# A change to a kernel

A Trainium2 kernel in Tile. Each change is traced through the code before it is run; then its result is given, and at the end why.

## The inputs

From the reference program:

~~~python
kernel_name = 'mk_seq_preln_d1_jaxref_r8_09df77'
_drawn_inputs = setup_inputs
def setup_inputs(seed: int=0):
    np.random.seed(seed)
    _w = jnp.asarray
    def _L0_attn_setup():
        import jax, jax.numpy as jnp
        import numpy as np
        HIDDEN = 512
        HEADS = 32
        D_K = HIDDEN // HEADS
        key = jax.random.key(seed)
        ks = jax.random.split(key, 5)
        scale = 1.0 / np.sqrt(HIDDEN)
        x = jax.random.normal(ks[0], (2, 256, HIDDEN), dtype=jnp.float32)
        w_q = jax.random.uniform(ks[1], (HIDDEN, HIDDEN), jnp.float32, -scale, scale)
        w_k = jax.random.uniform(ks[2], (HIDDEN, HIDDEN), jnp.float32, -scale, scale)
        w_v = jax.random.uniform(ks[3], (HIDDEN, HIDDEN), jnp.float32, -scale, scale)
        w_o = jax.random.uniform(ks[4], (HIDDEN, HIDDEN), jnp.float32, -scale, scale)
        return {'x': x, 'w_q': w_q, 'w_k': w_k, 'w_v': w_v, 'w_o': w_o}
    _L0_attn_in = _L0_attn_setup()
    def _L0_ffn_setup():
        import jax, jax.numpy as jnp
        import numpy as np
        import math
        SQRT7 = math.sqrt(7.0)
        EPS = 1e-05
        def int4_quant(x):
            beta = jnp.mean(jnp.abs(x), axis=-1, keepdims=True)
            x_q = jnp.clip(jnp.round(x * SQRT7 / (beta + EPS)), -8, 7)
            return x_q * (beta * SQRT7) / SQRT7
        def int8_quant(x):
            gamma = jnp.max(jnp.abs(x), axis=-1, keepdims=True)
            x_q = jnp.clip(jnp.round(x * 127.0 / (gamma + EPS)), -128, 127)
            return x_q * gamma / 127.0
        def bitlinear(x, w, scale):
            w_mean = jnp.mean(jnp.abs(w))
            w_q = jnp.clip(jnp.round(w / (w_mean + EPS)), -1.0, 1.0)
            w_eff = w_q * w_mean * scale
            return jnp.einsum('...i,oi->...o', x, w_eff)
        key = jax.random.key(seed)
        ks = jax.random.split(key, 4)
        H, I = (512, 1376)
        B, S = (2, 256)
        x = jax.random.normal(ks[0], (B, S, H), dtype=jnp.float32)
        w_gate = jax.random.uniform(ks[1], (I, H), jnp.float32, -1.0, 1.0) / np.sqrt(H)
        w_up = jax.random.uniform(ks[2], (I, H), jnp.float32, -1.0, 1.0) / np.sqrt(H)
        w_down = jax.random.uniform(ks[3], (H, I), jnp.float32, -1.0, 1.0) / np.sqrt(I)
        ones = jnp.ones((1,), jnp.float32)
        return {'x': x, 'w_gate': w_gate, 'w_up': w_up, 'w_down': w_down, 's_gate': ones, 's_up': ones, 's_down': ones}
    _L0_ffn_in = _L0_ffn_setup()
    _d = {'L0_attn_x': _L0_attn_in['x'], 'L0_attn_w_q': _L0_attn_in['w_q'], 'L0_attn_w_k': _L0_attn_in['w_k'], 'L0_attn_w_v': _L0_attn_in['w_v'], 'L0_attn_w_o': _L0_attn_in['w_o'], 'L0_ffn_w_gate': _L0_ffn_in['w_gate'], 'L0_ffn_w_up': _L0_ffn_in['w_up'], 'L0_ffn_w_down': _L0_ffn_in['w_down'], 'L0_ffn_s_gate': _L0_ffn_in['s_gate'], 'L0_ffn_s_up': _L0_ffn_in['s_up'], 'L0_ffn_s_down': _L0_ffn_in['s_down']}
    _x0 = _d['L0_attn_x']
    _d['L0_attn_x'] = jax.random.normal(jax.random.fold_in(jax.random.key(seed), 1), (2, 1024, 512), dtype=_x0.dtype)
    del _x0
    return _d
def setup_inputs(seed=0):
    import zlib
    import numpy as np
    out = dict(_drawn_inputs(seed))
    spreads = {}
    factors = {}
    for name, (base, spread) in spreads.items():
        noise = np.random.default_rng([zlib.crc32(name.encode()), seed]).standard_normal(out[name].shape)
        drawn = base * np.exp(spread * noise) if base else spread * noise
        out[name] = jnp.asarray(drawn.astype(out[name].dtype))
    for name, factor in factors.items():
        out[name] = (out[name] * factor).astype(out[name].dtype)
    return out
~~~

## The kernel

This version passes the check below. Parts that the changes do not touch are left out, as marked.

~~~python
import math
from collections import deque
from contextlib import ExitStack
import concourse.bass as bass
import concourse.tile as tile
from concourse import mybir
from concourse._compat import with_exitstack
from concourse.masks import make_identity
F32 = mybir.dt.float32
F32R = mybir.dt.float32r
BF16 = mybir.dt.bfloat16
FP8 = mybir.dt.float8e4
I32 = mybir.dt.int32
AF = mybir.ActivationFunctionType
ALU = mybir.AluOpType
AX = mybir.AxisListType
PSUM = bass.MemoryType.PSUM
DRAM = bass.MemoryType.DRAM
P = 128
SQRT7 = math.sqrt(7.0)
EPS = 1e-5
MAGIC = 1.5 * 2.0**23
RSQRT_SEED = 0x5F3759DF
SWAP16 = list(range(16, 32)) + list(range(16))
class Fillers:
    URGENT = 16
    WIDTH = {"proj": 4, "norm": 2, "ffn": 10, "back": 99}
    def __init__(self):
        self.now = self.slot = 0
        self.tasks = {kind: [] for kind in self.WIDTH}
        self.done = set()
        self.scores = 0
        self.held = []
        self.kind = "o"
    def add(self, name, gen, after=(), kind="proj", due=1e9):
        self.tasks[kind].append(
            {
                "name": name, "gen": gen, "after": set(after), "wake": 0, "take": False, "kind": "",
                "short": False, "due": due, "list": kind, "begun": False,
            }
        )
        self.tasks[kind].sort(key=lambda t: t["due"])
    def _bank(self):
        self.held = [x for x in self.held if x[1] is None or x[1] > self.now]
        kinds = [k for k, _ in self.held]
        if "o" not in kinds:
            return "o"
        return "s" if kinds.count("s") < self.scores else ""
    def _ready(self, task):
        if task["wake"] > self.now or not task["after"] <= self.done:
            return False
        return not task["take"] or self._bank()
    def _step(self, task):
        task["begun"] = True
        if task["take"]:
# ... lines 56 to 76 left out
    def _candidates(self):
        proj, norm, ffn = (self.tasks[k][: self.WIDTH[k]] for k in ("proj", "norm", "ffn"))
        urgent = [t for t in proj if t["due"] - self.slot < self.URGENT]
        return urgent + norm + ffn + proj[len(urgent) :]
    def urgent(self):
        return any(t["due"] - self.slot < self.URGENT for t in self.tasks["proj"])
    def left(self):
        return any(self.tasks.values())
    def _back(self):
        for task in list(self.tasks["back"]):
            if self._ready(task):
                self._step(task)
        for kind in ("proj", "norm"):
            for task in self.tasks[kind][: self.WIDTH[kind]]:
                if not task["begun"] and self._ready(task):
                    self._step(task)
    def run(self, budget, short=False):
        self._back()
        while budget > 0:
            task = next((t for t in self._candidates() if self._ready(t) and t["short"] >= short), None)
            if task is None:
                break
            budget -= self._step(task)
        self.now += 1
        return budget
    def turn(self):
        self._back()
        for task in self._candidates():
            while task in self.tasks[task["list"]] and self._ready(task):
                if self._step(task):
                    break
        self.now += 1
    def ensure(self, *names):
        start = self.now
        while not set(names) <= self.done:
            self.run(1e9)
            assert self.now - start < 400, names
@with_exitstack
# ... lines 115 to 129 left out
):
    nc = tc.nc
    ctx.enter_context(tc.manual_schedule())
    B, S, H = x.shape
    I = wgT.shape[1]
    NT = S // P
    KC = H // P
    NG = H // P
    QB = 512
    NQ = S // QB
    TQ = QB // P
    FC = (I + P - 1) // P
    SCALE = 0.25
    LEAD = 2
    const = ctx.enter_context(tc.tile_pool(name="const", bufs=1))
    sb = ctx.enter_context(tc.tile_pool(name="sb", bufs=1))
    sp = ctx.enter_context(tc.tile_pool(name="sp", bufs=3))
    dram = ctx.enter_context(tc.tile_pool(name="dram", bufs=1, space=DRAM))
    ps_s = ctx.enter_context(tc.tile_pool(name="ps_s", bufs=3, space=PSUM))
    ps_a = ctx.enter_context(tc.tile_pool(name="ps_a", bufs=1, space=PSUM))
    ps_o = ctx.enter_context(tc.tile_pool(name="ps_o", bufs=1, space=PSUM))
    fill = Fillers()
    eye = sb.tile([P, 512], F32, tag="tmp", name="eye", bufs=3)[:, :P]
    make_identity(nc, eye)
    identb = const.tile([P, P], BF16, name="identb")
    nc.vector.tensor_copy(identb, eye)
    identr = const.tile([P, P], F32R, name="identr")
    nc.vector.tensor_copy(identr, eye)
    ident = identr.bitcast(F32)
    onesr = const.tile([P, P], F32R, name="onesr")
# ... lines 160 to 162 left out
    lowrow = const.tile([P, 1], F32, name="lowrow")
# ... lines 164 to 166 left out
    second = const.tile([P, 1], I32, name="second")
# ... lines 168 to 170 left out
    negmagic = const.tile([P, 1], F32, name="negmagic")
    nc.vector.memset(negmagic, -MAGIC)
    mcols = [const.tile([P, TQ, P], F32R, name=f"mcols{k}") for k in range(2)]
    vst = [const.tile([P, 2, 4, 4, 32], F32, name=f"vst{k}") for k in range(1)]
# ... lines 175 to 180 left out
    wscale = [const.tile([P, 1], F32, name=f"wscale{m}") for m in range(3)]
    wg = const.tile([P, KC, I], FP8, name="wg")
    wu = const.tile([P, KC, I], FP8, name="wu")
    wd = const.tile([P, FC, H], FP8, name="wd")
    def wide(name):
        return sb.tile([P, 512], F32, tag="wide", name=name, bufs=2)
    def scores_psum(name):
        return ps_s.tile([P, 2, QB], F32, tag="s", name=name)
    def spare(name, dtype=F32, cols=512):
        if fill.kind == "s":
            return ps_s.tile([P, 2 * cols], dtype, tag="s", name=name)[:, :cols]
        return ps_o.tile([P, cols], dtype, tag="o", name=name)
    def inverse_root(dst, var, k, name):
        a = sp.tile([P, k], F32, tag="ra", name=f"ra_{name}")
        t = sp.tile([P, k], F32, tag="rt", name=f"rt_{name}")
        y = sp.tile([P, k], F32, tag="ry", name=f"ry_{name}")
        nc.vector.tensor_scalar(a, var, EPS, None, ALU.add)
        nc.vector.tensor_scalar(
            t.bitcast(I32), a.bitcast(I32), 1, None, ALU.logical_shift_right
        )
        nc.vector.tensor_scalar(
            y.bitcast(I32), t.bitcast(I32), -1, RSQRT_SEED, ALU.mult, ALU.add
        )
        for i in range(3):
            nc.vector.tensor_tensor(t, y, y, ALU.mult)
            nc.vector.scalar_tensor_tensor(t, t, -0.5, a, ALU.mult, ALU.mult)
            nc.vector.scalar_tensor_tensor(dst if i == 2 else y, t, 1.5, y, ALU.add, ALU.mult)
    xnT = {}
    def norm_inputs(b, half, fast, need=()):
        tiles = range(4 * half, 4 * half + 4)
        xs = {}
        for t in tiles:
            xs[t] = sb.tile([P, H], F32, tag="x", name=f"x_{b}_{t}", bufs=4)
            nc.sync.dma_start(xs[t], x[b, t * P : (t + 1) * P, :])
        yield ("gap", 4)
        mv = sp.tile([P, 4, 2], F32, tag="mv1", name=f"mv1_{b}_{half}")
        for i, t in enumerate(tiles):
            st = sp.tile([P, 6], F32, tag="bn", name=f"bn1_{b}_{t}")
# ... lines 219 to 221 left out
        r = sp.tile([P, 4], F32, tag="rstd1", name=f"rstd1_{b}_{half}")
# ... lines 223 to 225 left out
        xnT[b, half] = sb.tile([P, KC, QB], F32, tag=f"xnT{half}", name=f"xnT{b}_{half}")
# ... lines 227 to 241 left out
    qD = {
        (b, g, h): dram.tile([2, 8 * 32, QB], F32, name=f"qD_{b}_{g}_{h}")
# ... lines 244 to 247 left out
    kD = {(b, g): dram.tile([8 * 32, S], F32, name=f"kD_{b}_{g}") for b in range(B) for g in range(NG)}
    vD = {
        (b, g, s): dram.tile([P, NT, P], F32, name=f"vD_{b}_{g}_{s}")
# ... lines 251 to 254 left out
    wt = {}
    def done(names):
        while not set(names) <= fill.done:
            yield ("gap", 1)
    def proj_weights(ap, g, name):
        w = sb.tile([P, KC, P], F32, tag="w", name=name, bufs=4)
        nc.sync.dma_start(
            w, ap.rearrange("(c p) e -> p c e", p=P)[:, :, g * P : (g + 1) * P]
        )
        return w
    def project_qk(b, g, which, h, have):
# ... lines 266 to 275 left out
        ps = spare(f"ps{name}")
# ... lines 277 to 282 left out
        hi = sb.tile([P, QB], F32R, tag="hi", name=f"hi_{name}", bufs=2)
        lo = sb.tile([P, QB], F32R, tag="lo", name=f"lo_{name}", bufs=2)
        full = sb.tile([P, QB], F32, tag="full", name=f"full_{name}", bufs=1)
# ... lines 286 to 291 left out
        for l, part in enumerate((hi, lo)):
# ... lines 293 to 300 left out
    def doubled(w, s, name):
        d = sb.tile([P, 2, QB], F32, tag="e", name=name, bufs=4)[:, 0, :]
        d = d.rearrange("p (c r a d) -> p c r a d", c=KC, r=4, a=2)
        src = w.rearrange("p c (r s d) -> p c r s d", s=2, d=16)[:, :, :, s, :]
        for a in range(2):
            nc.gpsimd.tensor_copy(d[:, :, :, a, :], src)
        return d.rearrange("p c r a d -> p c (r a d)")
    def first_qk(n, which, h, w):
        b, hq, g, s = steps[n]
        name = f"{'qk'[which]}1_{n}_{h}"
        ps = spare(f"ps{name}")
# ... lines 312 to 315 left out
        if which == 0:
            qst[n] = [sb.tile([P, QB], F32R, tag="qst", name=f"qst_{n}_{l}", bufs=6) for l in range(2)]
# ... lines 318 to 320 left out
        if h == 0:
            kst[n] = sb.tile([P, S], F32R, tag="kst", name=f"kst_{n}", bufs=3)
        hi = sb.tile([P, QB], F32R, tag="hi", name=f"hi_{name}", bufs=2)
# ... lines 324 to 327 left out
    def step_k(n):
        b, _, g, s = steps[n]
        return kD[b, g].rearrange("(r s e) q -> s r e q", r=4, s=2)[s]
    def project_v(b, g, half, have):
        w = proj_weights(wvT, g, f"wv_{b}_{g}_{half}")
        yield ("gap", 4)
        yield from done(have)
        yield ("take",)
        ps = spare(f"psv_{b}_{g}_{half}")
# ... lines 337 to 358 left out
    steps = [
        (b, h, g, s) for b in range(B) for h in range(NQ) for g in range(NG) for s in range(2)
    ]
    kst, qst, vt = {}, {}, {}
    pm, mrow, probs = {}, {}, {}
    def load_k(n):
        kst[n] = sb.tile([P, S], F32R, tag="kst", name=f"kst_{n}", bufs=3)
        nc.sync.dma_start(kst[n].bitcast(F32), step_k(n))
    def load_q(n):
        b, h, g, s = steps[n]
        qst[n] = []
        for l in range(2):
            q = sb.tile([P, QB], F32R, tag="qst", name=f"qst_{n}_{l}", bufs=6)
            rows = qD[b, g, h][l].rearrange("(r s e) q -> s r e q", r=4, s=2)[s]
            nc.sync.dma_start(q.bitcast(F32), rows)
            qst[n].append(q)
    def load_v(n):
        b, h, g, s = steps[n]
        vt[n] = sb.tile([P, NT, 4, 32], F32, tag="v", name=f"v_{n}", bufs=2)
        nc.sync.dma_start(vt[n].rearrange("p t r e -> p (t r e)"), vD[b, g, s].rearrange("p t e -> p (t e)"))
    def max_tile(n, i, j):
        if i == 0 and n not in pm:
            pm[n] = sp.tile([P, TQ, 2, 4], F32, tag="pm", name=f"pm_{n}")
        return scores_psum(f"psm_{n}_{i}_{j}")
    def max_mm(n, i, j, ps, l):
        kh, t = divmod(i, TQ)
        for r in (2 * j, 2 * j + 1):
            rows = slice(32 * r, 32 * r + 32)
            nc.tensor.matmul(
                ps[:, r % 2, :],
                qst[n][l][rows, t * P : (t + 1) * P],
                kst[n][rows, kh * QB : (kh + 1) * QB],
                start=(l == 0),
                stop=(l == 1),
            )
    def max_reduce(n, i, j, ps):
        kh, t = divmod(i, TQ)
        nc.vector.tensor_reduce(pm[n][:, t, kh, 2 * j : 2 * j + 2], ps, AX.X, ALU.max, negate=True)
    def max_parts(n):
        m = sp.tile([P, TQ, 4], F32, tag="m", name=f"m_{n}")
        p = pm.pop(n)
        nc.vector.tensor_tensor(m, p[:, :, 0, :], p[:, :, 1, :], ALU.min)
        cols = mcols[n % 2].rearrange("p t (r c) -> p t r c", r=4)
        nc.vector.tensor_copy(cols[:, :, :, 0], m)
        nc.vector.tensor_tensor(cols[:, :, :, 1], m, cols[:, :, :, 0].bitcast(F32), ALU.subtract)
    def max_rows(n):
        ps = scores_psum(f"psn_{n}")[:, 0, :]
        for t in range(TQ):
            nc.tensor.matmul(
                ps[:, t * P : (t + 1) * P], mcols[n % 2][:, t, :], identr, start=True, stop=True
            )
        mrow[n] = sb.tile([P, QB], F32R, tag="mrow", name=f"mrow_{n}", bufs=2)
        nc.scalar.copy(mrow[n], ps)
    probs = {}
    def exp_mm(n, i, j, ps, l):
        for r in (2 * j, 2 * j + 1):
            rows = slice(32 * r, 32 * r + 32)
            if l < 2:
                left, right = kst[n][rows, i * P : (i + 1) * P], qst[n][l][rows, :]
            else:
                rows = slice(32 * r, 32 * r + 2)
                left, right = onesr[rows, :], mrow[n][rows, :]
            nc.tensor.matmul(ps[:, r % 2, :], left, right, start=(l == 0), stop=(l == 2))
    def exponentials(n, i, j, ps):
        e = sb.tile([P, 2, QB], F32, tag="e", name=f"e_{n}_{i}_{j}", bufs=4)
        nc.scalar.activation(e, ps, AF.Exp, scale=SCALE)
        probs.setdefault((n, i), {})[j] = e
    def scores(exps, maxs):
        es = [(*x, scores_psum(f"pse_{x[0]}_{x[1]}_{x[2]}")) for x in exps]
        ms = [(*x, max_tile(*x)) for x in maxs]
# ... lines 429 to 438 left out
    acc, po, OT = {}, {}, {}
    def weigh_values(n, i):
        if i == 0:
            acc[n] = ps_a.tile([P, QB], F32, tag="a", name=f"pso_{n}")
# ... lines 443 to 451 left out
        if i == NT - 1:
            po[n] = sb.tile([P, QB], F32, tag="po", name=f"po_{n}", bufs=3)
            nc.scalar.copy(po[n], acc[n])
    def normalise(n):
        b, h, g, _ = steps[n]
        p0, p1 = po.pop(n - 1), po.pop(n)
        dD = dram.tile([4, 2, QB], F32, name=f"dD_{n}")
        rD = dram.tile([4, 2, QB], F32, name=f"rD_{n}")
        yield ("gap", 3)
        for s, p in enumerate((p0, p1)):
            nc.sync.dma_start(dD[:, s, :], p[16 * (1 - s) :: 32, :])
        yield ("gap", 3)
        k = 8 * QB // P
        den = sp.tile([P, k], F32, tag="den", name=f"den_{n}", bufs=2)
        nc.sync.dma_start(den, bass.AP(dD.tensor, dD.offset, [[k, P], [1, k]]))
        yield ("gap", 4)
        nc.vector.copy_predicated(p0, second.to_broadcast([P, QB]), p1)
        nc.vector.reciprocal(den, den)
        yield ("gap", 2)
        nc.sync.dma_start(bass.AP(rD.tensor, rD.offset, [[k, P], [1, k]]), den)
        yield ("gap", 3)
        rden = sb.tile([P, QB], F32, tag="rden", name=f"rden_{n}", bufs=1)
        nc.sync.dma_start(
            rden, bass.AP(rD.tensor, rD.offset, [[QB, 8], [0, 16], [1, QB]])
        )
        yield ("gap", 4)
        OT[b, h, g] = sb.tile([P, QB], F32, tag="OT", name=f"OT_{b}_{h}_{g}", bufs=5)
        nc.gpsimd.tensor_tensor(OT[b, h, g], p0, rden, ALU.mult)
    def normalise_last(n):
        b, h, g, _ = steps[n]
        p0, p1 = po.pop(n - 1), po.pop(n)
        den = sb.tile([P, QB], F32, tag="rden", name=f"den_{n}", bufs=1)
        nc.scalar.copy(den, acc.pop(n))
        ot = sb.tile([P, QB], F32, tag="OT", name=f"OT_{b}_{h}_{g}", bufs=5)
        for i in range(TQ):
            cols = slice(i * P, (i + 1) * P)
            nc.vector.copy_predicated(den[:, cols], second.to_broadcast([P, P]), p0[:, cols])
            nc.vector.copy_predicated(p0[:, cols], second.to_broadcast([P, P]), p1[:, cols])
            nc.vector.stream_shuffle(den[:, cols], den[:, cols], SWAP16)
            nc.vector.reciprocal(den[:, cols], den[:, cols])
            nc.vector.tensor_tensor(ot[:, cols], p0[:, cols], den[:, cols], ALU.mult)
        OT[b, h, g] = ot
    wo = []
    def load_wo():
        for g in range(NG):
            t = const.tile([P, H], F32, name=f"wo{g}")
            nc.sync.dma_start(t, woT[g * P : (g + 1) * P, :])
            wo.append(t)
        yield ("gap", 1)
    mats = (
        [
            (ap, [(c, n, P, min(512, I - n)) for c in range(KC) for n in range(0, I, 512)])
            for ap in (wgT, wuT)
        ]
        + [(wdT, [(c, 0, min(P, I - c * P), H) for c in range(FC)])]
    )
    wsum, whalf = {}, {}
    def load_raw(m, i, name):
        ap, parts = mats[m]
        c, n, rows, cols = parts[i]
        t = sb.tile([P, 512], F32, tag="raw", name=f"{name}{m}_{c}_{n}", bufs=4)
        nc.gpsimd.dma_start(t[:rows, :cols], ap[c * P : c * P + rows, n : n + cols])
        return t
    def weight_sums():
        for m in range(3):
            wsum[m] = const.tile([P, 12], F32, name=f"wsum{m}")
            nc.gpsimd.memset(wsum[m], 0.0)
        todo = [(m, i) for m in range(3) for i in range(len(mats[m][1]))]
        raw = deque()
        for k in range(len(todo) + 3):
            if k < len(todo):
                raw.append(load_raw(*todo[k], "raw"))
            if k >= 3:
                m, i = todo[k - 3]
                c, n, rows, cols = mats[m][1][i]
                junk = sb.tile([P, 512], BF16, tag="junk", name=f"junk{m}_{i}", bufs=1)
# ... lines 528 to 534 left out
    def weight_means():
        tot = sp.tile([P, 3], F32, tag="wtot", name="wtot")
# ... lines 537 to 539 left out
        ps = spare("pswm")
        nc.tensor.matmul(ps[:, 0:3], ones, tot, start=True, stop=True)
        mean = sp.tile([P, 3], F32, tag="wmean", name="wmean")
# ... lines 543 to 547 left out
        h = const.tile([P, 3, 2], F32, name="whalf")
# ... lines 549 to 551 left out
    def weight_quant(m):
        h = whalf[0]
        parts = mats[m][1]
        raw = deque(load_raw(m, i, "raws") for i in range(2))
        yield ("gap", 2)
        for i, (c, n, rows, cols) in enumerate(parts):
# ... lines 558 to 560 left out
            low = sb.tile([P, 512], BF16, tag="low", name=f"low{m}_{i}", bufs=2)[:rows, :cols]
# ... lines 562 to 568 left out
    x2, stat = {}, {}
    def until(*what):
        while any(order >= 0 and f"{stage}_{order}" not in fill.done for stage, order in what):
            yield ("gap", 1)
    def output_proj(b, h, tiles):
        k = f"{b}_{h}_{tiles[0]}"
        w = len(tiles)
        xr = {}
        def residual(i):
            t = h * TQ + i
            xr[i] = wide(f"xr_{b}_{t}")
            nc.sync.dma_start(xr[i], x[b, t * P : (t + 1) * P, :])
        residual(tiles[0])
        mv = sp.tile([P, TQ, 2], F32, tag="mv2", name=f"mv2_{k}", bufs=3)[:, :w, :]
        for j, i in enumerate(tiles):
            if j + 1 < w:
                residual(tiles[j + 1])
            yield ("take",)
            ps = spare(f"psy_{b}_{h}_{i}")
            for g in range(NG):
                while (b, h, g) not in OT:
                    yield ("gap", 1)
                nc.tensor.matmul(
                    ps,
                    OT[b, h, g][:, i * P : (i + 1) * P],
                    wo[g],
                    start=(g == 0),
                    stop=(g == NG - 1),
                )
                if g < NG - 1:
                    yield ("pe", 860.0)
            yield from until(("ffn", (b * NQ + h) * TQ + i - 6))
            x2[b, h, i] = sb.tile([P, H], F32, tag="x2", name=f"x2_{b}_{h}_{i}", bufs=6)
            nc.vector.tensor_tensor(x2[b, h, i], ps, xr.pop(i), ALU.add)
            yield ("give",)
            yield ("pe", 860.0)
            st = sp.tile([P, 6], F32, tag="bn", name=f"bn2_{b}_{h}_{i}")
            nc.vector.bn_stats(st, x2[b, h, i])
            nc.vector.bn_aggr(mv[:, j, :], st)
        r, neg, dev, beta, a, c3, cg = (
            sp.tile([P, TQ], F32, tag=tag, name=f"{tag}_{k}", bufs=3)[:, :w]
            for tag in ("rstd2", "neg", "dev", "beta", "a4", "c3", "cg")
        )
        inverse_root(r, mv[:, :, 1], w, f"2_{k}")
        nc.vector.tensor_scalar(neg, mv[:, :, 0], -1.0, None, ALU.mult)
        yield ("gap", 1)
        for j, i in enumerate(tiles):
            junk = sb.tile([P, 512], BF16, tag="junk", name=f"junkx_{b}_{h}_{i}", bufs=1)
            nc.scalar.activation(
                junk, x2[b, h, i], AF.Abs, bias=neg[:, j : j + 1], accum_out=dev[:, j : j + 1]
            )
        yield ("gap", 1)
        nc.vector.scalar_tensor_tensor(beta, dev, 1.0 / H, r, ALU.mult, ALU.mult)
        nc.vector.tensor_scalar(a, beta, EPS, None, ALU.add)
        nc.vector.reciprocal(a, a)
        nc.vector.scalar_tensor_tensor(a, a, SQRT7, r, ALU.mult, ALU.mult)
        nc.vector.tensor_scalar(cg, beta, wscale[0], None, ALU.mult)
        nc.vector.tensor_tensor(cg, cg, cg, ALU.mult)
        nc.vector.scalar_tensor_tensor(c3, beta, wscale[1], cg, ALU.mult, ALU.mult)
        for j, i in enumerate(tiles):
            stat[b, h, i] = (mv[:, j, 0:1], a[:, j : j + 1], c3[:, j : j + 1])
    chunks = [(n, min(512, I - n)) for n in range(0, I, 512)]
    xqT, inter, iq = {}, {}, {}
    def ffn_input(b, h, i, last):
        k = f"{b}_{h}_{i}"
        order = (b * NQ + h) * TQ + i
        yield from until(("input", order - 1), ("product", order - 2))
        mean, a, _ = stat[b, h, i]
        xt = x2[b, h, i]
        xn = sb.tile([P, H], F32, tag="tmp", name=f"xn2_{k}", bufs=3)
# ... lines 639 to 644 left out
        xq = sb.tile([P, H], BF16, tag="xq", name=f"xq_{k}", bufs=1)
# ... lines 646 to 649 left out
        ps = spare(f"psxq_{k}", BF16, 1024)
        for c in range(KC):
            nc.tensor.transpose(ps[:, c * P : (c + 1) * P], xq[:, c * P : (c + 1) * P], identb)
        xqT[order] = sb.tile([P, KC, P], BF16, tag="xqT", name=f"xqT_{k}", bufs=2)
# ... lines 654 to 657 left out
    chunks = [(n, min(512, I - n)) for n in range(0, I, 512)]
    def ffn_product(b, h, i, last):
        k = f"{b}_{h}_{i}"
        order = (b * NQ + h) * TQ + i
        yield from until(("input", order), ("product", order - 1), ("quant", order - 2))
        xT = xqT.pop(order)
        inter[order] = sb.tile([P, I], F32, tag="inter", name=f"inter_{k}", bufs=2)
        g2 = {}
        def product(name, w, n, size):
            ps = spare(name)[:, :size]
            for c in range(KC):
                nc.tensor.matmul(
                    ps, xT[:, c, :], w[:, c, n : n + size], start=(c == 0), stop=(c == KC - 1)
                )
            return ps
        def gate(j):
            n, size = chunks[j]
            yield ("take",)
            ps = product(f"pg_{k}_{n}", wg, n, size)
            g2[j] = sb.tile([P, 512], F32, tag="g2", name=f"g2_{k}_{n}", bufs=2)[:, :size]
            nc.scalar.activation(g2[j], ps, AF.Relu)
            if last:
                nc.scalar.activation(g2[j], g2[j], AF.Square)
            else:
                nc.gpsimd.tensor_tensor(g2[j], g2[j], g2[j], ALU.mult)
            yield ("give",)
            yield ("pe", 900.0)
        def up(j):
            n, size = chunks[j]
            yield ("take",)
            ps = product(f"pu_{k}_{n}", wu, n, size)
            nc.vector.tensor_tensor(inter[order][:, n : n + size], ps, g2.pop(j), ALU.mult)
            yield ("give",)
            yield ("pe", 900.0)
        for f, j in ((gate, 0), (gate, 1), (up, 0), (gate, 2), (up, 1), (up, 2)):
            yield from f(j)
    def ffn_output(b, h, i, last):
        k = f"{b}_{h}_{i}"
        t = h * TQ + i
        order = (b * NQ + h) * TQ + i
        yield from until(("product", order))
        c3 = stat[b, h, i][2]
        v = inter.pop(order)
        gm, d, f, cd = (
            sp.tile([P, 1], F32, tag=s, name=f"{s}_{k}", bufs=4) for s in ("gm", "d8", "f8", "cd")
        )
        nc.vector.tensor_reduce(gm, v, AX.X, ALU.max, apply_absolute_value=True)
# ... lines 705 to 713 left out
        iq = sb.tile([P, I], BF16, tag="iq", name=f"iq_{k}", bufs=2)
        nc.scalar.activation(iq, v, AF.Identity, bias=negmagic)
# ... lines 716 to 718 left out
        iqT = sb.tile([P, FC, P], BF16, tag="iqT", name=f"iqT_{k}", bufs=1)
        for first, end in ((0, 8), (8, FC)):
# ... lines 721 to 736 left out
        yield ("gap", 1)
        yield ("take",)
        py = spare(f"py_{k}")
        for c in range(FC):
            rows = min(P, I - c * P)
            nc.tensor.matmul(
                py, iqT[:rows, c, :], wd[:rows, c, :], start=(c == 0), stop=(c == FC - 1)
            )
            if c in (3, 7):
                yield ("pe", 900.0)
        fill.done.add(f"down_{order}")
        y = sb.tile([P, H], F32, tag="tmp", name=f"y_{k}", bufs=3)
        nc.vector.scalar_tensor_tensor(y, py, cd, x2.pop((b, h, i)), ALU.mult, ALU.add)
        yield ("give",)
        yield ("pe", 700.0)
        yield ("gap", 2)
        nc.sync.dma_start(out[b, t * P : (t + 1) * P, :], y)
    def now(gen):
        for _ in gen:
            pass
    firsts = [norm_inputs(0, half, True) for half in range(2)]
    next(firsts[0])
    wk1 = proj_weights(wkT, 0, "wk1")
    wq1 = proj_weights(wqT, 0, "wq1")
    for k, ap in enumerate((s_gate, s_up, s_down)):
        t = const.tile([P, 1], F32, name=f"scale{k}")
        nc.sync.dma_start(t, ap.partition_broadcast(P))
        s_sb.append(t)
    early = [project_v(0, 0, half, ["ln_0_1"]) for half in range(2)]
    for gen in early:
        next(gen)
    next(firsts[1])
    w2 = {(s, k): doubled(w, s, f"w{'qk'[k]}2_{s}") for s in range(2) for k, w in ((1, wk1), (0, wq1))}
    for _ in range(5):
        next(firsts[0])
    fill.kind = "s"
    now(firsts[0])
    for _ in range(5):
# ... lines 775 to 777 left out
    fill.kind = "o"
    def first(n, *which):
        for k, h in which:
            yield ("take",)
            first_qk(n, k, h, w2[n, k])
            yield ("give",)
            yield ("pe", 3440.0)
    def keep_keys():
        yield ("gap", 2)
        for n in range(2):
            nc.sync.dma_start(step_k(n), kst[n].bitcast(F32))
    def due_k(n):
        return NT * n - 5
    def due_v(n):
        return NT * n + 8
# ... lines 793 to 799 left out
    for half in range(2):
# ... lines 801 to 803 left out
    for b in range(B):
# ... lines 805 to 814 left out
        for g in range(NG):
            n = first_step[b, 0, g]
            if b or g:
                fill.add(f"k_{b}_{g}_0", project_qk(b, g, 1, 0, have[:1]), due=due_k(n))
                fill.add(f"k_{b}_{g}_1", project_qk(b, g, 1, 1, have), [f"k_{b}_{g}_0"], due=due_k(n))
                fill.add(f"q_{b}_{g}_0", project_qk(b, g, 0, 0, have[:1]), due=due_k(n))
                for half in range(2):
                    fill.add(f"v_{b}_{g}_{half}", project_v(b, g, half, [have[half]]), due=due_v(n))
            fill.add(f"q_{b}_{g}_1", project_qk(b, g, 0, 1, have), due=due_k(first_step[b, 1, g]))
    LE = NT + LEAD
    NSTEP = len(steps)
    fill.add("sums", weight_sums(), ["first_1"], "back")
    fill.add("wo", load_wo(), ["sums"], "back")
    fill.add("means", weight_means(), ["sums"], "back")
    for m in range(3):
        fill.add(f"quant{m}", weight_quant(m), [f"quant{m - 1}"] if m else ["means"], "back")
    ffns = deque()
    for b in range(B):
        for h in range(NQ):
            last = b == B - 1 and h == NQ - 1
            ready = [f"norm_{b}_{h}_{g}" for g in range(NG - last)] + ["wo"]
            for tiles in ((0, 1), (2, 3)) if b == B - 1 else (tuple(range(TQ)),):
                name = f"out_{b}_{h}_{tiles[0]}"
                ffns.append((name, output_proj(b, h, tiles), ready, 0))
                for i in tiles:
                    order = (b * NQ + h) * TQ + i
                    quants = [f"quant{m}" for m in range(3)]
                    for stage, gen in (("input", ffn_input), ("product", ffn_product), ("ffn", ffn_output)):
                        after = [name] if stage == "input" else quants
                        due = 3 * order + {"input": 5, "product": 3, "ffn": 1}[stage]
                        ffns.append((f"{stage}_{order}", gen(b, h, i, last), after, due))
    def feed():
        while ffns and set(ffns[0][2]) <= fill.done | {ffns[0][2][0]}:
            name, gen, after, due = ffns.popleft()
            fill.add(name, gen, after, "ffn", due)
    SHARE, MORE = 1300.0, 1800.0
    left = 0.0
    for T in range(LE + NT * NSTEP + 1):
        fill.slot = T
        ne, ie = divmod(T - LE, NT)
        nm, im = divmod(T, NT)
        nw, iw = divmod(T - LE - 1, NT)
        fill.scores = int(T < LE - 1 or T >= NT * NSTEP)
# ... lines 858 to 863 left out
        if (T - 8) % NT == 0 and 0 <= (T - 8) // NT < NSTEP:
# ... lines 865 to 867 left out
            load_v(n)
        if T in (TQ, NT):
            fill.ensure(f"first_{T // NT}")
        if im == 0 and 0 < nm <= NSTEP:
            max_parts(nm - 1)
        exps = [(ne, ie, j) for j in range(2)] if 0 <= ne < NSTEP else []
        maxs = [(nm, im, j) for j in (1, 0)] if nm < NSTEP else []
        mixed = bool(exps and maxs)
        if mixed:
            scores(exps[:1], maxs[:1])
        elif exps:
            scores(exps, [])
        if 0 <= nw < NSTEP:
            weigh_values(nw, iw)
            if iw == NT - 1 and nw % 2 and nw < NSTEP - 1:
                b, h, g, _ = steps[nw]
                fill.add(f"norm_{b}_{h}_{g}", normalise(nw), (), "back")
        feed()
        fill.run(100.0, short=True)
        if mixed:
            scores(exps[1:], maxs[1:])
        elif maxs:
            scores([], maxs)
        if im == 1 and 0 < nm <= NSTEP:
            max_rows(nm - 1)
        share = MORE if fill.urgent() else SHARE
        left = fill.run(min(share + left, share))
    fill.scores = 3
    normalise_last(NSTEP - 1)
    while ffns or fill.left():
        feed()
        fill.turn()
def kernel(
    L0_attn_x,
    L0_attn_w_q,
    L0_attn_w_k,
    L0_attn_w_v,
    L0_attn_w_o,
    L0_ffn_w_gate,
    L0_ffn_w_up,
    L0_ffn_w_down,
    L0_ffn_s_gate,
    L0_ffn_s_up,
    L0_ffn_s_down,
):
    import numpy as np
    import concourse.bacc as bacc
    from concourse.bass_utils import run_bass_kernel_spmd
    given = {
        "x": L0_attn_x,
        "wqT": np.asarray(L0_attn_w_q).T,
        "wkT": np.asarray(L0_attn_w_k).T,
        "wvT": np.asarray(L0_attn_w_v).T,
        "woT": np.asarray(L0_attn_w_o).T,
        "wgT": np.asarray(L0_ffn_w_gate).T,
        "wuT": np.asarray(L0_ffn_w_up).T,
        "wdT": np.asarray(L0_ffn_w_down).T,
        "s_gate": L0_ffn_s_gate,
        "s_up": L0_ffn_s_up,
        "s_down": L0_ffn_s_down,
    }
    nc = bacc.Bacc("TRN2", target_bir_lowering=False, num_devices=1)
    arrays, args = {}, []
    for name, a in given.items():
        a = np.ascontiguousarray(a)
        arrays[f"in_{name}"] = a
        args.append(
            nc.dram_tensor(f"in_{name}", a.shape, mybir.dt.from_np(a.dtype), kind="ExternalInput").ap()
        )
    shape = arrays["in_x"].shape
    args.append(nc.dram_tensor("out", shape, F32, kind="ExternalOutput").ap())
    with tile.TileContext(nc) as tc:
        kernel_body(tc, *args)
    r = run_bass_kernel_spmd(nc, [arrays], core_ids=[0])
    return r.results[0]["out"]
~~~

## The check

Each version is built for the chip and then run in the instruction-level simulator with its race detector on. The run must end, and the outputs must be finite and agree with the reference within bounds. A version can fail by a data race, a semaphore race, a deadlock, NaN or inf, wrong values, a read of memory that it has not written, or a refusal by the build. The simulator fills memory that was never written with NaN and refuses most reads of bytes that still belong to an earlier tile. Tile gives a tile its slot at its first write; tiles of one tag take their slots in the order in which the code first writes them, while other ready work may be reordered; a deadlock over slots is found when the kernel is built.

## Change 1, to the kernel above

~~~diff
--- before.py
+++ after.py
@@ -111,6 +111,53 @@
         while not set(names) <= self.done:
             self.run(1e9)
             assert self.now - start < 400, names
+class Line:
+    AHEAD = 0.4
+    LAG = {"PE": 0.3, "ACT": 0.15, "DVE": 0.1, "POOL": 0.15}
+    def __init__(self, banks):
+        self.banks = banks
+        self.open = [0.0] * len(banks)
+        self.engine = dict.fromkeys(self.LAG, 0.0)
+        self.events = {}
+        self.tasks = []
+    def add(self, gen, order):
+        self.tasks.append({"gen": gen, "order": order, "ready": 0.0, "want": next(gen), "bank": None})
+    def _start(self, task):
+        engine, _, what = task["want"]
+        after = what.get("after", ())
+        if not all(e in self.events for e in after):
+            return None
+        start = max([task["ready"], self.engine[engine]] + [self.events[e] for e in after])
+        if what.get("bank"):
+            start = max(start, min(self.open))
+        return start
+    def run(self):
+        while self.tasks:
+            found = None
+            for task in self.tasks:
+                start = self._start(task)
+                if start is None:
+                    continue
+                key = start + self.AHEAD * task["order"]
+                if found is None or key < found[0]:
+                    found = (key, start, task)
+            _, start, task = found
+            engine, us, what = task["want"]
+            if what.get("bank"):
+                k = self.open.index(min(self.open))
+                self.open[k] = 1e9
+                task["bank"] = k
+            self.bank = self.banks[task["bank"]] if task["bank"] is not None else None
+            self.engine[engine] = start + us
+            task["ready"] = start + us + self.LAG[engine]
+            if what.get("done"):
+                self.events[what["done"]] = task["ready"]
+            if what.get("free"):
+                self.open[task["bank"]] = task["ready"]
+            try:
+                task["want"] = next(task["gen"])
+            except StopIteration:
+                self.tasks.remove(task)
 @with_exitstack
 def kernel_body(
     ctx: ExitStack,
@@ -477,20 +524,29 @@
         yield ("gap", 4)
         OT[b, h, g] = sb.tile([P, QB], F32, tag="OT", name=f"OT_{b}_{h}_{g}", bufs=5)
         nc.gpsimd.tensor_tensor(OT[b, h, g], p0, rden, ALU.mult)
-    def normalise_last(n):
-        b, h, g, _ = steps[n]
-        p0, p1 = po.pop(n - 1), po.pop(n)
-        den = sb.tile([P, QB], F32, tag="rden", name=f"den_{n}", bufs=1)
-        nc.scalar.copy(den, acc.pop(n))
-        ot = sb.tile([P, QB], F32, tag="OT", name=f"OT_{b}_{h}_{g}", bufs=5)
-        for i in range(TQ):
-            cols = slice(i * P, (i + 1) * P)
-            nc.vector.copy_predicated(den[:, cols], second.to_broadcast([P, P]), p0[:, cols])
-            nc.vector.copy_predicated(p0[:, cols], second.to_broadcast([P, P]), p1[:, cols])
-            nc.vector.stream_shuffle(den[:, cols], den[:, cols], SWAP16)
-            nc.vector.reciprocal(den[:, cols], den[:, cols])
-            nc.vector.tensor_tensor(ot[:, cols], p0[:, cols], den[:, cols], ALU.mult)
-        OT[b, h, g] = ot
+    tokens = {}
+    def divide(ps, s, tiles):
+        ps = ps.rearrange("p (t r e) -> p t r e", r=4, e=32)
+        n = ps.shape[1]
+        r = sp.tile([P, TQ, 4, 1], F32, tag="den", name=f"rtok_{s}_{tiles.start}", bufs=2)[:, :n]
+        nc.vector.reciprocal(r, ps[:, :, :, 16 * (1 - s) : 16 * (1 - s) + 1])
+        nc.vector.tensor_tensor(
+            tokens[0].rearrange("p t (r e) -> p t r e", r=4)[:, tiles, :, 16 * s : 16 * s + 16],
+            ps[:, :, :, 16 * s : 16 * s + 16],
+            r.to_broadcast([P, n, 4, 16]),
+            ALU.mult,
+        )
+    def first_tokens(n):
+        tokens[0] = sb.tile([P, TQ, P], F32, tag="full", name="tokens", bufs=1)
+        p = po.pop(n)
+        yield ("gap", 2)
+        yield ("take",)
+        ps = spare(f"pst_{n}")
+        for t in range(TQ):
+            nc.tensor.transpose(ps[:, t * P : (t + 1) * P], p[:, t * P : (t + 1) * P], ident)
+        divide(ps, 0, slice(0, TQ))
+        yield ("give",)
+        yield ("pe", 900.0)
     wo = []
     def load_wo():
         for g in range(NG):
@@ -751,6 +807,214 @@
         yield ("pe", 700.0)
         yield ("gap", 2)
         nc.sync.dma_start(out[b, t * P : (t + 1) * P, :], y)
+    def partial_output(b, h):
+        xr = {}
+        def residual(i):
+            t = h * TQ + i
+            xr[i] = wide(f"xr_{b}_{t}")
+            nc.sync.dma_start(xr[i], x[b, t * P : (t + 1) * P, :])
+        residual(0)
+        for i in range(TQ):
+            if i + 1 < TQ:
+                residual(i + 1)
+            yield ("take",)
+            ps = spare(f"psy_{b}_{h}_{i}")
+            for g in range(NG - 1):
+                nc.tensor.matmul(
+                    ps, OT[b, h, g][:, i * P : (i + 1) * P], wo[g], start=(g == 0), stop=(g == NG - 2)
+                )
+                if g < NG - 2:
+                    yield ("pe", 860.0)
+            yield from until(("ffn", (b * NQ + h) * TQ + i - 6))
+            x2[b, h, i] = sb.tile([P, H], F32, tag="x2", name=f"x2_{b}_{h}_{i}", bufs=6)
+            nc.vector.tensor_tensor(x2[b, h, i], ps, xr.pop(i), ALU.add)
+            yield ("give",)
+            yield ("pe", 860.0)
+    def the_end(n):
+        b, h, g, _ = steps[n]
+        banks = [ps_s.tile([P, 2, 512], F32, tag="s", name=f"end_{k}")[:, j, :] for k in range(3) for j in range(2)]
+        banks.append(ps_o.tile([P, 512], F32, tag="o", name="end_o"))
+        banks.append(ps_a.tile([P, 512], F32, tag="a", name="end_a"))
+        line = Line(banks)
+        p1 = po.pop(n)
+        ot = sb.tile([P, QB], F32, tag="OT", name=f"OT_{b}_{h}_{g}", bufs=5)
+        stats = sp.tile([P, TQ, 2], F32, tag="mv2", name="mv2_end", bufs=3)
+        names = ("rstd2", "neg", "dev", "beta", "a4", "c3", "cg")
+        r, neg, dev, beta, a, c3, cg = (
+            sp.tile([P, TQ], F32, tag=tag, name=f"{tag}_end", bufs=3) for tag in names
+        )
+        def values(k):
+            tiles = slice(2 * k, 2 * k + 2)
+            cols = [slice(t * P, (t + 1) * P) for t in (2 * k, 2 * k + 1)]
+            yield "PE", 0.6, {"bank": True}
+            ps = line.bank[:, : 2 * P]
+            for j in range(2):
+                nc.tensor.transpose(ps[:, j * P : (j + 1) * P], p1[:, cols[j]], ident)
+            yield "DVE", 0.6, {"free": True}
+            divide(ps, 1, tiles)
+            yield "PE", 0.6, {"bank": True}
+            ps = line.bank[:, : 2 * P]
+            for j in range(2):
+                nc.tensor.transpose(ps[:, j * P : (j + 1) * P], tokens[0][:, 2 * k + j, :], ident)
+            yield "ACT", 0.4, {"free": True, "done": f"ot{k}"}
+            nc.scalar.copy(ot[:, 2 * k * P : 2 * (k + 1) * P], ps)
+        def output(i):
+            yield "PE", 1.8, {"bank": True, "after": (f"ot{i // 2}",)}
+            ps = line.bank
+            xt = x2[b, h, i]
+            nc.tensor.matmul(ps, ident, xt, start=True, stop=False)
+            nc.tensor.matmul(ps, ot[:, i * P : (i + 1) * P], wo[g], start=False, stop=True)
+            yield "ACT", 0.6, {}
+            nc.scalar.copy(xt, ps)
+            yield "DVE", 0.9, {"free": True, "done": f"moments{i}"}
+            st = sp.tile([P, 6], F32, tag="bn", name=f"bn2_end_{i}")
+            nc.vector.bn_stats(st, ps)
+            nc.vector.bn_aggr(stats[:, i, :], st)
+        def scales(k):
+            c = slice(2 * k, 2 * k + 2)
+            yield "DVE", 0.2, {"after": tuple(f"moments{i}" for i in (2 * k, 2 * k + 1)), "done": f"neg{k}"}
+            nc.vector.tensor_scalar(neg[:, c], stats[:, c, 0], -1.0, None, ALU.mult)
+            yield "DVE", 2.5, {"done": f"rstd{k}"}
+            inverse_root(r[:, c], stats[:, c, 1], 2, f"2_end_{k}")
+            yield "DVE", 1.3, {"after": (f"dev{2 * k}", f"dev{2 * k + 1}"), "done": f"scale{k}"}
+            nc.vector.scalar_tensor_tensor(beta[:, c], dev[:, c], 1.0 / H, r[:, c], ALU.mult, ALU.mult)
+            nc.vector.tensor_scalar(a[:, c], beta[:, c], EPS, None, ALU.add)
+            nc.vector.tensor_scalar(cg[:, c], beta[:, c], wscale[0], None, ALU.mult)
+            nc.vector.reciprocal(a[:, c], a[:, c])
+            nc.vector.tensor_tensor(cg[:, c], cg[:, c], cg[:, c], ALU.mult)
+            nc.vector.scalar_tensor_tensor(a[:, c], a[:, c], SQRT7, r[:, c], ALU.mult, ALU.mult)
+            nc.vector.scalar_tensor_tensor(c3[:, c], beta[:, c], wscale[1], cg[:, c], ALU.mult, ALU.mult)
+        def deviation(i):
+            yield "ACT", 0.9, {"after": (f"neg{i // 2}",), "done": f"dev{i}"}
+            junk = sb.tile([P, 512], BF16, tag="junk", name=f"junkx_end_{i}", bufs=1)
+            nc.scalar.activation(
+                junk, x2[b, h, i], AF.Abs, bias=neg[:, i : i + 1], accum_out=dev[:, i : i + 1]
+            )
+        def place(tag, shape, k, bufs):
+            return [sb.tile(shape, F32, tag=tag, name=f"end_{tag}_{j}", bufs=bufs) for j in range(k)]
+        quad = [t.bitcast(BF16) for t in place("qst", [P, QB], TQ, 6)]
+        xqs, xT = [q[:, :H] for q in quad], [q[:, H:].rearrange("p (c t) -> p c t", c=KC) for q in quad]
+        xns = place("raw", [P, 512], TQ, 4)
+        v = place("inter", [P, I], 2, 2)
+        for half in range(2):
+            v.append(place(f"xnT{half}", [P, KC * QB], 1, 1)[0][:, :I])
+        iq = [sb.tile([P, I], BF16, tag="iq", name=f"end_iq_{j}", bufs=2) for j in range(2)]
+        iq += [t.bitcast(BF16)[:, :I] for t in place("v", [P, NT * P], 2, 2)]
+        pairs = place("e", [P, 2, QB], 4, 4)
+        iqT = [t.bitcast(BF16)[:, : FC * P] for t in place("kst", [P, S], 3, 3)]
+        iqT.append(pairs.pop().rearrange("p j q -> p (j q)").bitcast(BF16)[:, : FC * P])
+        g2 = [t[:, j, :] for t in pairs for j in range(2)]
+        def inputs(i):
+            mean, scale = stats[:, i, 0:1], a[:, i : i + 1]
+            first = i == 0
+            yield ("DVE", 0.5, {"after": ("scale0",)}) if first else ("POOL", 1.1, {"after": (f"scale{i // 2}",)})
+            xn, xq = xns[i], xqs[i]
+            (nc.vector if first else nc.gpsimd).tensor_scalar(xn, x2[b, h, i], mean, scale, ALU.subtract, ALU.mult)
+            yield "DVE", 0.8, {}
+            nc.vector.tensor_scalar(xn, xn, -8.0, 7.0, ALU.max, ALU.min)
+            nc.vector.tensor_scalar(xq, xn, MAGIC, -MAGIC, ALU.add, ALU.add)
+            yield "PE", 0.35, {"bank": True}
+            ps = line.bank.bitcast(BF16)
+            for c in range(KC):
+                nc.tensor.transpose(ps[:, c * P : (c + 1) * P], xq[:, c * P : (c + 1) * P], identb)
+            yield "ACT", 0.5, {"free": True, "done": f"x{i}"}
+            nc.scalar.copy(xT[i].rearrange("p c t -> p (c t)"), ps[:, : KC * P])
+        def product(w, i, n, size):
+            ps = line.bank[:, :size]
+            for c in range(KC):
+                nc.tensor.matmul(
+                    ps, xT[i][:, c, :], w[:, c, n : n + size], start=(c == 0), stop=(c == KC - 1)
+                )
+            return ps
+        def gate(i, j):
+            n, size = chunks[j]
+            k = len(chunks) * i + j
+            t = g2[k % len(g2)][:, :size]
+            yield "PE", 0.0021 * size, {"bank": True, "after": (f"x{i}",)}
+            ps = product(wg, i, n, size)
+            yield "ACT", 0.6, {"free": True, "after": (f"p{k - len(g2)}",) if k >= len(g2) else ()}
+            nc.scalar.activation(t, ps, AF.Relu)
+            yield "ACT", 0.6, {"done": f"g{k}"}
+            nc.scalar.activation(t, t, AF.Square)
+        def up(i, j):
+            n, size = chunks[j]
+            k = len(chunks) * i + j
+            yield "PE", 0.0021 * size, {"bank": True, "after": (f"x{i}",)}
+            ps = product(wu, i, n, size)
+            yield "DVE", 0.7, {"free": True, "after": (f"g{k}",), "done": f"p{k}"}
+            nc.vector.tensor_tensor(v[i][:, n : n + size], ps, g2[k % len(g2)][:, :size], ALU.mult)
+        halves = ((0, 8), (8, FC))
+        scale = {}
+        def scale_out(i):
+            gm, d, f, cd = (
+                sp.tile([P, 1], F32, tag=t, name=f"{t}_end_{i}", bufs=4) for t in ("gm", "d8", "f8", "cd")
+            )
+            cc = c3[:, i : i + 1]
+            yield "DVE", 1.6, {"after": tuple(f"p{len(chunks) * i + j}" for j in range(len(chunks)))}
+            nc.vector.tensor_reduce(gm, v[i], AX.X, ALU.max, apply_absolute_value=True)
+            yield "DVE", 0.8, {}
+            nc.vector.tensor_scalar(gm, gm, cc, None, ALU.mult)
+            nc.vector.tensor_scalar(d, gm, EPS, None, ALU.add)
+            nc.vector.tensor_scalar(cd, gm, 1.0 / 127.0, wscale[2], ALU.mult, ALU.mult)
+            nc.vector.reciprocal(d, d)
+            nc.vector.tensor_scalar(f, d, 127.0, cc, ALU.mult, ALU.mult)
+            scale[i] = cd
+            for k, (first, end) in enumerate(halves):
+                cols = slice(first * P, min(end * P, I))
+                yield "DVE", (0.75, 0.3)[k], {"done": f"v{i}_{k}"}
+                nc.vector.tensor_scalar(v[i][:, cols], v[i][:, cols], f, MAGIC, ALU.mult, ALU.add)
+        def down_part(i, k):
+            first, end = halves[k]
+            cols = slice(first * P, min(end * P, I))
+            yield "ACT", (1.1, 0.45)[k], {"after": (f"v{i}_{k}",)}
+            nc.scalar.activation(iq[i][:, cols], v[i][:, cols], AF.Identity, bias=negmagic)
+            yield "PE", (0.6, 0.3)[k], {"bank": True}
+            ps = line.bank.bitcast(BF16)
+            for c in range(first, end):
+                rows = min(P, I - c * P)
+                nc.tensor.transpose(
+                    ps[:rows, (c - first) * P : (c - first + 1) * P], iq[i][:, c * P : c * P + rows], identb
+                )
+            yield "ACT", (1.0, 0.6)[k], {"free": True, "done": f"t{i}_{k}"}
+            full = min(end, I // P)
+            nc.scalar.copy(iqT[i][:, first * P : full * P], ps[:, : (full - first) * P])
+            if full < end:
+                rows = I - full * P
+                nc.scalar.copy(
+                    iqT[i][:rows, full * P : end * P], ps[:rows, (full - first) * P : (end - first) * P]
+                )
+        def down(i):
+            t = h * TQ + i
+            yield "PE", 1.9, {"bank": True, "after": (f"t{i}_0",)}
+            ps = line.bank
+            def part(first, end):
+                for c in range(first, end):
+                    rows = min(P, I - c * P)
+                    nc.tensor.matmul(
+                        ps, iqT[i][:rows, c * P : (c + 1) * P], wd[:rows, c, :], start=(c == 0), stop=(c == FC - 1)
+                    )
+            part(*halves[0])
+            yield "PE", 0.7, {"after": (f"t{i}_1",)}
+            part(*halves[1])
+            yield "DVE", 0.75, {"free": True}
+            y = xns[i]
+            nc.vector.scalar_tensor_tensor(y, ps, scale[i], x2.pop((b, h, i)), ALU.mult, ALU.add)
+            nc.sync.dma_start(out[b, t * P : (t + 1) * P, :], y)
+        for k in range(2):
+            line.add(values(k), 2 * k)
+            line.add(scales(k), 2 * k)
+        for i in range(TQ):
+            line.add(output(i), 2 * (i // 2))
+            line.add(deviation(i), 2 * (i // 2))
+            line.add(inputs(i), i)
+            for j in range(len(chunks)):
+                line.add(gate(i, j), i)
+                line.add(up(i, j), i)
+            line.add(scale_out(i), i)
+            for k in range(2):
+                line.add(down_part(i, k), i)
+            line.add(down(i), i)
+        line.run()
     def now(gen):
         for _ in gen:
             pass
@@ -833,6 +1097,9 @@
         for h in range(NQ):
             last = b == B - 1 and h == NQ - 1
             ready = [f"norm_{b}_{h}_{g}" for g in range(NG - last)] + ["wo"]
+            if last:
+                ffns.append((f"part_{b}_{h}", partial_output(b, h), ready, 100))
+                continue
             for tiles in ((0, 1), (2, 3)) if b == B - 1 else (tuple(range(TQ)),):
                 name = f"out_{b}_{h}_{tiles[0]}"
                 ffns.append((name, output_proj(b, h, tiles), ready, 0))
@@ -882,6 +1149,8 @@
             if iw == NT - 1 and nw % 2 and nw < NSTEP - 1:
                 b, h, g, _ = steps[nw]
                 fill.add(f"norm_{b}_{h}_{g}", normalise(nw), (), "back")
+            if iw == NT - 1 and nw == NSTEP - 2:
+                fill.add("tokens", first_tokens(nw), (), "ffn", 0)
         feed()
         fill.run(100.0, short=True)
         if mixed:
@@ -892,11 +1161,10 @@
             max_rows(nm - 1)
         share = MORE if fill.urgent() else SHARE
         left = fill.run(min(share + left, share))
-    fill.scores = 3
-    normalise_last(NSTEP - 1)
     while ffns or fill.left():
         feed()
         fill.turn()
+    the_end(NSTEP - 1)
 def kernel(
     L0_attn_x,
     L0_attn_w_q,
~~~

### Trace

**Step 1. Hunks in order.**
- `class Line`: a build-time list scheduler over eight PSUM banks. It touches no memory; it decides emission order and hands out the banks.
- `normalise_last` is removed (sb tag "rden", `acc.pop`). `tokens`, `divide` and `first_tokens` are added (sb tag "full", sp tag "den", one spare bank).
- `partial_output`: sums heads g = 0..2 plus the residual into `x2` for b=1, h=1.
- `the_end`: takes ps_s (3 tiles x 2 banks), ps_o and ps_a, and reuses sb tags OT, qst, raw, inter, xnT0/1, iq, v, e, kst and junk.
- The `ffns` list: for the last block only `part_1_1` is queued. `first_tokens` is added at `nw == NSTEP - 2`. `fill.scores = 3` is removed and `the_end` is called last.

**Step 2. Loop numbers.** S=1024 gives NT=8, NQ=2, NG=4, NSTEP=32, LE=10, so T runs 0..266. Step 30 ends at T = 11 + 247 = 258 and step 31 at T = 266. `normalise` runs for odd nw up to 29 and pops po[28] and po[29]. `first_tokens` pops po[30] and `the_end` pops po[31], so each is popped once. Tag "po" has 3 slots. po[29] was last read at `copy_predicated`, ten gaps after T=250, so po[31] has a slot beside po[28] and po[30].

**Step 3. Does the layout in `divide` match the old one?** `normalise` takes denominators from `p[16 * (1 - s) :: 32, :]`, and `second` selects p1's values. After transposition a column is 32r+e. The reciprocal reads e = 16(1-s) and the product reads e = 16s..16s+15. Step 30 (s=0) fills columns 0..15 of every 32 and step 31 fills 16..31, so `tokens[0]` is fully written before `values` transposes it. The reciprocal has shape [P,n,4,1], broadcast to [P,n,4,16]. The DVE product has one PSUM and one SBUF input, which the PSUM page of the Trainium skill permits (one PSUM tensor input at most).

**Step 4. Tag "full", one slot.** The last projection writing it is q_1_3_1, due at step 30's first slot, T=240. Step 30's scores need that projection, so it is emitted before T=258. `tokens[0]` is 4*128*4 = 2048 bytes, the same as `full`. The "den" tile is 64 bytes in a tag holding 128, and den_29 plus one rtok make two.

**Step 5. Can the filler loop spin without `scores = 3`?** At T=266 `T >= NT * NSTEP` holds (256), so `fill.scores` stays 1: one "o" and one "s" bank. `partial_output` holds a bank through `until(("ffn", order - 6))`, orders 6..9, and the others use the second bank. Part waits for norm_1_1_2, which ends about 19 gaps after T=250, near T=260. `out_1_0_2` waits for ffn_4 and ffn_5, and its norms ended near T=211. Both would have to hold a bank at once while an older FFN still lacks one. With orders 4..7 ready from about T=147 that is improbable, but `_step` is partly left out, so it stays a small doubt.

**Step 6. x2 slots.** Six slots. Tile 12+i reuses what tile 6+i leaves, and `until` places the write after ffn_{6+i} is emitted. `out_1_0_*` sorts ahead (due 0 against 100). `part` appears in no other task's `after`, and `fill.left()` drains it before `the_end`.

**Step 7. Can `Line` emit a consumer before its producer?** Events are set when a step is chosen, and `next(gen)` emits its body before the next choice. The chain is ot{k} → output → moments → neg → dev → scale → x{i} → gate → g → up → p → v{i}_k → t{i}_k → down. Every cross-task link has an `after`. The links without one, such as rstd before the scale step and stats within `output`, lie inside one generator.

**Step 8. Can two tasks own one bank?** A taken bank has `open` = 1e9, so it is taken again only if nothing else can start. `up` waits for g{k} while holding a bank, but gate(i,j) precedes up(i,j) in the list with the same start, so the gate already has its bank. A gate with k ≥ 6 waits for p{k-6}, two tokens lower and favoured by 0.8 in the key. `down` holds a bank until t{i}_1, which needs another, but only four downs exist. With eight banks something always frees one. Bank reuse is emitted after the last read: "free" marks `divide`, the copies to `ot` and `xT`, bn_stats, the relu, the product, the iqT copies and the final sum.

**Step 9. First tile of output.** values(0) transposes po[31] columns 0..255, divides, transposes tokens and copies to `ot`. output(0) does identity × x2 with `start=True`, then ot × wo[3] with `start=False`, into one 512-word bank. No other group touches that bank in between, so the first matmul clears and the second adds. ACT then rewrites x2 after PE has read it, a tracked hazard.

**Step 10. Reused slots.** `place` asks for qst 4 of 6, raw 4 of 4, inter 2 of 2, xnT one each, v 2, e 4 of 4 and kst 3 of 3; the 2 iq tiles come from `sb.tile` directly. Sizes: qst 2048 bytes holds two 512-element bf16 halves. kst 4096 bytes holds 1408 bf16 (2816). v 4096 holds 1376 bf16. xnT 8192 holds 1376 fp32. No tag grows. All earlier users were emitted before `the_end`, so waiting on them makes no cycle. g2 has six halves, guarded by p{k-6}.

**Step 11. The odd tail, c=10.** rows = 1376-1280 = 96. The transpose writes ps[:96, 256:384], the copy takes `:rows`, and the matmul reads `:rows`. v[i] gets 512+512+352 columns before its maximum. Eight bf16 transposes fill 2048 bytes, one bank.

**Step 12. Operand legality.** GpSimd's `tensor_scalar` has SBUF operands only. ACT and DVE read bf16 or fp32 PSUM and write SBUF. Transposes keep the input dtype. The views use F32-to-BF16 `bitcast`, which doubles the last dimension; the printed old code casts only between equal widths. Nothing printed forbids it and the last dimension is contiguous, so an unsupported builder form remains the residual risk.

**Step 13. Arithmetic.** c3 and a keep the printed formulas. Rounding is by MAGIC after clipping to -8..7, and v*f + MAGIC is followed by `bias=negmagic` as before. Output rows h*TQ+i for i=0..3 are all stored.

**Step 14. Weighing.** No certain fault was found. The riskiest new access is the shared use of eight PSUM banks, closed by `self.open[k] = 1e9` and the "free" steps. Lesser doubts are the widening bitcast and the filler with one "s" bank. The forecast is a pass.

Verdict before the run: it passes the check (chance of passing: 79 in 100).

### Result

The version deadlocked.

~~~text
DeadlockException: Deadlock detected!
Tile end_1_12817 (needed by I-12883, InstMatmult from kernel.py::858) is waiting for a slot of tag 's' of pool 'ps_s' (bufs=3); all of that tag's slots are held by end_0_12814, end_0_12815, end_1_12816.
If the tiles on a line above must be live at the same time, raise bufs= for their tag or give some of them another tag.
  line 1207, in kernel: with tile.TileContext(nc) as tc:
~~~

## Trying a fix

The message says that end_1_12817 needs a slot of tag 's' while end_0_12814, end_0_12815 and end_1_12816 hold all three. In `the_end`, the expression `ps_s.tile(...)[:, j, :]` stands inside both `for k in range(3)` and `for j in range(2)`, so `tile` is called six times. Each name `end_{k}` therefore appears twice, and each two-bank tile yields one half. `Line.run` prefers untouched banks, whose `open` is 0.0, so the fourth entry, end_1_12817, is reached early. The first three tiles stay live because `Line` hands their banks out again later, and those uses follow the waiting matmult. That line of the change set off the deadlock. Three calls must supply six views. More `bufs` would exceed the eight PSUM banks. The `place` lists call once per counted tile and need no mending.

~~~diff
--- before.py
+++ after.py
@@ -833,5 +833,6 @@
     def the_end(n):
         b, h, g, _ = steps[n]
-        banks = [ps_s.tile([P, 2, 512], F32, tag="s", name=f"end_{k}")[:, j, :] for k in range(3) for j in range(2)]
+        ends = [ps_s.tile([P, 2, 512], F32, tag="s", name=f"end_{k}") for k in range(3)]
+        banks = [t[:, j, :] for t in ends for j in range(2)]
         banks.append(ps_o.tile([P, 512], F32, tag="o", name="end_o"))
         banks.append(ps_a.tile([P, 512], F32, tag="a", name="end_a"))
~~~

Three tiles now fill the three slots of 's', and their six halves with end_o and end_a make the eight distinct banks that `Line` assumes. The emission order is unchanged. The build reached the closing of `TileContext`, so the bitcasts traced and the filler loop ended. Two halves of one tile now serve unrelated tasks, which adds dependencies only within each bank. A slot fault elsewhere or a wrong value hidden by the deadlock remains possible, but the recounted slots favour a pass. Chance of passing: 88 in 100.

The patched version passed the check.

The run confirms that three two-bank tiles, each sliced twice, remove the shortage, and that no second fault fails this check; the patched version was not run on a chip. The patch cures the fault for the check. It gives up no part of the change, since `Line` still receives eight banks, and adds no ordering of its own. The printed code shows no other place to mend. The single hunk was tested alone.

## Why change 1 failed

The rule that decides the case comes from how Tile hands out slots: tiles of one tag that are live together cannot outnumber its `bufs`, and each call of `tile` makes a new tile, even under a repeated name. Before the change, `scores` made at most two "s" tiles per call of its mixed form, and `spare` made one only where `fill.kind` was "s", and otherwise an "o" tile. Each served one short use, so its slot came free for the next. `the_end` is the first code to keep a whole set of "s" tiles for repeated use.

On a chip. The build stops while the instructions are being ordered, so no program exists and nothing reaches a chip.

The trace in hindsight. Step 1 went wrong: it recorded "ps_s (3 tiles x 2 banks)", the evident intent, without evaluating both loops around the `ps_s.tile` call. Steps 8 and 14 inherit the error through "With eight banks" and "eight PSUM banks". As written, the list asks for 6 x 2 + 1 + 1 = 14 PSUM banks, while the PSUM page of the Trainium skill gives eight per partition.

Step 10 counted slots for the reused sb tags but never for "s".

Step 4 counted one rtok tile, but `divide` runs three times (once in `first_tokens`, twice in `values`). That does no harm, since each tile is read only inside its own call. Step 4 also put the due slot of q_1_3_1 at 240, but `due_k` is `NT * n - 5`, which is 235 for step 30; this too does no harm, because 235 is still before T=258.

The doubts of steps 5 and 12, one spare "s" bank and the widening `bitcast`, stand unaltered in the patched version, so neither made the failing version fail.

To carry over. When a change builds a list of tile views in a comprehension, count how often the `.tile` call itself is evaluated and compare that number with the tag's `bufs`, if the tiles are kept and reused together.
